# A change to a kernel

A Trainium2 kernel in Tile for eight cores. Each change is traced through the code before it is run; then its result is given, and at the end why.

## The inputs

From the reference program:

~~~python
kernel_name = 'mk_adaln_d1_jaxref_r8_2c10f5'
~~~

The reference program's inputs, by name, type and shape, before any split over the cores:

~~~text
L0_attn_hidden_states: bfloat16 [16, 256, 128]
L0_attn_Wq: bfloat16 [256, 128]
L0_attn_Wk: bfloat16 [256, 128]
L0_attn_Wv: bfloat16 [128, 128]
L0_attn_Wo: bfloat16 [128, 128]
L0_ffn_Ws: bfloat16 [128, 8]
L0_ffn_bs: bfloat16 [8]
L0_ffn_W1: bfloat16 [8, 128, 512]
L0_ffn_b1: bfloat16 [8, 512]
L0_ffn_W2: bfloat16 [8, 512, 128]
L0_ffn_b2: bfloat16 [8, 128]
L0_c: bfloat16 [16, 128]
L0_wmod: bfloat16 [128, 768]
~~~

## The kernel

This version passes the check below.

~~~python
import math
import ml_dtypes
import numpy as np
import concourse.bass as bass
from concourse import mybir
from concourse.libnrt import PhysicalAddress, get_dma_mask_from_physical, logical_to_physical_core_id
ACTF = mybir.ActivationFunctionType
ALU = mybir.AluOpType
AX = mybir.AxisListType
BF = mybir.dt.bfloat16
F32 = mybir.dt.float32
F16 = mybir.dt.float16
ALL = ("core_a", "core_b", "hbm")
ITERS = 6
NSPLIT = 2
NEARLY = 6
NDVE = 3
QKV1 = 6.0
KQ = "p"
NFILL = 10
CB = -20.0
PTB = 8.0
WTB = -19.0
BIASAT = 5
LATED = (0,)
HBANKS = [0, 1, 2, 3, 4, 5]
EBANKS = [5, 4, 3, 2, 1, 0]
W1B = 0.0
PRIO = 15.0
LAG = 3
USEP = 0
ORDER = (0, 1, 4, 2, 3, 5, 6, 7)
LATE = {"PE": 0.12, "POOL": 1.2, "DVE": 0.1, "ACT": 0.1}
LATEAT = 27.0
WINDOW = {"PE": 0.35, "POOL": 0.4, "DVE": 0.1, "ACT": 0.1}
BOOST0 = 4.0
BOOSTR = -6.0
HOW = {(0, 0): "DDPS", (0, 2): "DDPS", (1, 0): "DDPS", (1, 2): "DDPS"}
def input_shard_spec():
    return {
        "L0_attn_hidden_states": (ALL, None, None),
        "L0_c": (ALL, None),
    }
def _consts():
    p = np.arange(128)
    ident = np.eye(128, dtype=np.float32)
    tri = (p[:, None] <= p[None, :]).astype(np.float32)
    row0 = np.zeros((128, 128), np.float32)
    row0[0] = 1.0
    cb = np.concatenate([ident, tri, row0], axis=1).astype(ml_dtypes.bfloat16)
    tau = p % 16
    onehot = (tau[:, None] == np.arange(16)[None, :]).astype(np.float32)
    even = ((p % 32) < 16).astype(np.float32)
    s = [16.0 ** -(k + 1) for k in range(ITERS + 1)]
    tb = [tau * (s[k + 1] - s[k]) for k in range(ITERS - 1)] + [-tau * s[ITERS - 1]]
    tb = np.stack([tau * s[0], tau * s[1]] + tb[1:], axis=1)
    blk = (p[:, None] // 8 == np.arange(4)[None, :]).astype(np.float32)
    cf = np.concatenate([ident, even[:, None], 1.0 - even[:, None], tb, blk], axis=1).astype(np.float32)
    return cb, cf, onehot.astype(np.float16)
def _order(tasks, banks):
    last_w, readers = {}, {}
    for i, t in enumerate(tasks):
        d = set()
        for k in t["r"]:
            if k in last_w:
                d.add(last_w[k])
        for k in t["w"]:
            if k in last_w:
                d.add(last_w[k])
            d |= readers.get(k, set())
        for k in t["r"]:
            readers.setdefault(k, set()).add(i)
        for k in t["w"]:
            last_w[k] = i
            readers[k] = set()
        d.discard(i)
        t["deps"] = d
    n = len(tasks)
    tail = [0.0] * n
    succ = [[] for _ in range(n)]
    for i, t in enumerate(tasks):
        for j in t["deps"]:
            succ[j].append(i)
    for i in range(n - 1, -1, -1):
        t = tasks[i]
        tail[i] = t["dur"] + t["lat"] + max([tail[j] for j in succ[i]], default=0.0)
    users = {}
    for i, t in enumerate(tasks):
        for b in t["uses"]:
            users.setdefault(b, set()).add(i)
    where = {}
    bank_free = {b: 0.0 for bs in banks.values() for b in bs}
    holder = {}
    free, end, done = {}, {}, set()
    pe, rows = [-1], [0.0] * 4
    left = set(range(n))
    while left:
        cand = []
        for i in left:
            t = tasks[i]
            if any(j not in done for j in t["deps"]):
                continue
            st = max([t["at"], free.get(t["eng"], 0.0)] + [end[j] for j in t["deps"]])
            if t["eng"] == "PE":
                row = t["mode"]
                if row < 0 <= pe[0]:
                    st = max(st, max(rows) + 0.11)
                elif pe[0] < 0 <= row:
                    st = st + 0.11
                if row >= 0:
                    st = max(st, rows[row])
            if t["alloc"]:
                st = max(st, min(bank_free[b] for b in banks[t["alloc"][1]]))
                if st == float("inf"):
                    continue
            cand.append((st, i))
        assert cand, "no task can start"
        first = min(cand)
        eng = tasks[first[1]]["eng"]
        lim = first[0] + (LATE if first[0] > LATEAT else WINDOW).get(eng, 0.0)
        best, i = max(
            (c for c in cand if tasks[c[1]]["eng"] == eng and c[0] <= lim),
            key=lambda c: (tasks[c[1]]["prio"] or tail[c[1]] + tasks[c[1]]["boost"], -c[1]),
        )
        t = tasks[i]
        t["start"] = best
        fin = best + t["dur"]
        free[t["eng"]] = fin
        end[i] = fin + t["lat"]
        if t["eng"] == "PE":
            pe[0] = t["mode"]
            if t["mode"] >= 0:
                rows[t["mode"]] = best + 0.43
        if t["alloc"]:
            name, g = t["alloc"][:2]
            b = min(banks[g], key=lambda z: (bank_free[z], z))
            bank_free[b] = float("inf")
            where[name] = b
            t["bank"] = b
        done.add(i)
        left.discard(i)
        for nm in t["uses"]:
            users[nm].discard(i)
            if not users[nm]:
                b = where[nm]
                bank_free[b] = fin + 0.15
    return sorted(range(n), key=lambda i: (tasks[i]["start"], i))
def kernel(tc, ins, outs):
    nc = tc.nc
    x_in = ins["L0_attn_hidden_states"]
    out = outs[0]
    cb_np, cf_np, oh_np = _consts()
    cb_d = nc.inline_tensor(cb_np, name="cb_table")
    cf_d = nc.inline_tensor(cf_np, name="cf_table")
    oh_d = nc.inline_tensor(oh_np, name="oh_table")
    NF = cf_np.shape[1]
    ET = mybir.EngineType
    from contextlib import ExitStack
    with ExitStack() as ctx:
        sb = ctx.enter_context(tc.tile_pool(name="sb", bufs=1))
        BANKS = {"p": [0, 1, 2, 3, 4, 5], "o": [6, 7], "h": HBANKS, "e": EBANKS}
        bank = [
            ctx.enter_context(tc.tile_pool(name=f"bank{i}", bufs=1, space=bass.MemoryType.PSUM)) for i in range(8)
        ]
        ctx.enter_context(tc.manual_schedule(engines={ET.PE, ET.Activation, ET.DVE, ET.SP, ET.Pool}))
        names = set()
        def tile(shape, dt, name):
            assert name not in names
            names.add(name)
            return sb.tile(shape, dt, name=name)
        x = tile([128, 4, 128], BF, "x")
        cT = tile([128, 2], BF, "cT")
        cb = tile([128, 384], BF, "cb")
        wq = tile([128, 2, 128], BF, "wq")
        wkk = tile([128, 2, 128], BF, "wkk")
        wv = tile([128, 128], BF, "wv")
        wo = tile([128, 128], BF, "wo")
        wmod = tile([128, 768], BF, "wmod")
        cf = tile([128, NF], F32, "cf")
        oh = tile([128, 16], F16, "oh")
        xp = tile([128, 2, 2, 128], BF, "xp")
        ws = tile([128, 8], BF, "ws")
        bs = tile([128, 8], BF, "bs")
        b1 = tile([128, 8, 4], BF, "b1")
        b2 = tile([32, 128], BF, "b2")
        w1 = tile([128, 8, 512], BF, "w1")
        w2 = tile([128, 8, 4, 128], BF, "w2")
        ones = tile([128, 128], BF, "ones")
        neghalf = tile([128, 4], F32, "neghalf")
        vaug = tile([128, 4, 16, 9], BF, "vaug")
        every = tile([128, 2, 8, 256], BF, "every")
        dummy = tile([128, 512], BF, "dummy")
        xv = x_in[:].rearrange("b (i p) d -> p (b i) d", p=128)
        nc.sync.dma_start(out=x[:, 0:2], in_=xv[:, 0:2])
        with nc.allow_non_contiguous_dma(reason="256 elements"):
            nc.sync.dma_start(out=cT[:], in_=ins["L0_c"][:].rearrange("b d -> d b"))
        nc.sync.dma_start(out=cb[:], in_=cb_d[:, :])
        nc.sync.dma_start(out=wkk[:], in_=ins["L0_attn_Wk"][:].rearrange("(p g) i -> p g i", g=2))
        nc.sync.dma_start(out=wq[:], in_=ins["L0_attn_Wq"][:].rearrange("(p g) i -> p g i", g=2))
        nc.sync.dma_start(out=wmod[:], in_=ins["L0_wmod"][:, :])
        nc.sync.dma_start(out=x[:, 2:4], in_=xv[:, 2:4])
        nc.sync.dma_start(out=wv[:], in_=ins["L0_attn_Wv"][:, :])
        nc.gpsimd.dma_start(out=cf[:], in_=cf_d[:, :])
        nc.gpsimd.dma_start(out=wo[:], in_=ins["L0_attn_Wo"][:, :])
        steps = [tile([128, 16], F32, f"steps{k}") for k in range(ITERS)]
        for k in range(ITERS):
            nc.gpsimd.memset(steps[k][:], 16.0 ** -(k + 1))
        nc.vector.memset(ones[:], 1.0)
        nc.vector.memset(dummy[:], 0.0)
        nc.gpsimd.memset(every[:], 0.0)
        nc.vector.memset(neghalf[:], -0.5)
        nc.vector.memset(bs[:], 0.0)
        nc.vector.memset(vaug[:], 1.0)
        nc.sync.dma_start(out=xp[:], in_=x_in[:].rearrange("b (q j) d -> q b j d", j=2))
        nc.sync.dma_start(out=ws[:], in_=ins["L0_ffn_Ws"][:, :])
        nc.sync.dma_start(out=bs[0:1, :], in_=ins["L0_ffn_bs"][:].unsqueeze(0))
        nc.sync.dma_start(out=b1[:], in_=ins["L0_ffn_b1"][:].rearrange("e (p c) -> p e c", c=4))
        for i in range(4):
            nc.sync.dma_start(out=b2[8 * i : 8 * i + 8, :], in_=ins["L0_ffn_b2"][:, :])
        nc.sync.dma_start(out=oh[:], in_=oh_d[:, :])
        for h in range(2):
            nc.sync.dma_start(
                out=w1[:, 4 * h : 4 * h + 4, :],
                in_=ins["L0_ffn_W1"][:].rearrange("e d f -> d e f")[:, 4 * h : 4 * h + 4, :],
            )
            nc.sync.dma_start(
                out=w2[:, 4 * h : 4 * h + 4, :, :],
                in_=ins["L0_ffn_W2"][:].rearrange("e (p c) d -> p e c d", c=4)[:, 4 * h : 4 * h + 4],
            )
        identb = cb[:, 0:128]
        tri = cb[:, 128:256]
        row0 = cb[:, 256:384]
        identf = cf[:, 0:128]
        even = cf[:, 128:129]
        odd = cf[:, 129:130]
        tab = cf[:, 130 : 131 + ITERS]
        blk = cf[0:32, 131 + ITERS : 135 + ITERS]
        tri4 = tri.unsqueeze(1).to_broadcast([128, 4, 128])
        warm = tile([128, 1], F32, "warm")
        nc.scalar.activation(warm[:], ones[:, 0:1], ACTF.Gelu_apprx_tanh)
        hT = tile([128, 512], BF, "hT")
        qT = tile([128, 2, 512], BF, "qT")
        kF = tile([128, 2, 512], BF, "kF")
        kE = tile([128, 2, 512], BF, "kE")
        kO = tile([128, 2, 512], BF, "kO")
        yT = tile([128, 512], BF, "yT")
        x1 = tile([128, 4, 128], F32, "x1")
        h2T = tile([128, 512], BF, "h2T")
        wT = tile([128, 5, 128], BF, "wT")
        wog = tile([128, 2, 128], BF, "wog")
        modc = tile([128, 2, 2, 2], F32, "modc")
        gcol = tile([128, 2], F32, "gcol")
        g = tile([128, 2, 128], F32, "g")
        tasks = []
        P = {}
        base_boost = [0.0]
        def T(eng, dur, fn, r=(), w=(), lat=0.1, alloc=None, uses=(), at=0.0, boost=0.0, mode=-1, prio=None):
            boost = boost + base_boost[0]
            uses = list(uses)
            if alloc:
                uses.append(alloc[0])
            tasks.append(
                dict(
                    eng=eng, dur=dur, fn=fn, r=list(r), w=list(w), lat=lat, alloc=alloc, uses=uses, at=at,
                    boost=boost, mode=mode, prio=prio,
                )
            )
        def PE(fn, cols, **k):
            T("PE", max(cols / 1200.0, 0.027), fn, **k)
        def PEW(fn, cols, **k):
            T("PE", 0.03 + cols / 2400.0, fn, **k)
        def ACT(fn, cols, ap=0, **k):
            T("ACT", 0.05 + cols / 1200.0 + 0.093 * ap, fn, **k)
        def DVE(fn, cols, rate=960.0, fix=0.068, **k):
            T("DVE", fix + cols / rate, fn, **k)
        def POOL(fn, dur, **k):
            T("POOL", dur, fn, **k)
        for key, when in (
            ("x0", 2.65), ("cT", 2.7), ("cb", 3.1), ("wk", 3.3), ("wq", 3.5), ("wmod", 4.1), ("x1in", 4.4), ("wv", 4.6),
            ("cf", 3.6), ("wo", 4.6), ("xp", 6.0), ("ws", 6.0), ("bs", 6.0), ("b1", 6.5), ("b2", 6.5), ("oh", 6.5),
            ("w1a", 9.0), ("w2a", 10.6), ("w1b", 12.2), ("w2b", 13.8),
        ):
            T("dma_" + key, 0.0, None, w=[key], at=when, lat=0.0)
        def layernorm(tag, src, srckeys, b, k, dst, dkey):
            mv = tile([128, 2, 2], F32, f"mv{tag}")
            st = tile([128, 2, 6], F32, f"st{tag}")
            ve = tile([128, 2], F32, f"ve{tag}")
            rs = tile([128, 2], F32, f"rs{tag}")
            xh = tile([128, 2, 128], BF, f"xh{tag}")
            for i in range(2):
                DVE(lambda i=i: nc.vector.bn_stats(st[:, i, :], src[:, i, :]), 128, r=srckeys, w=[f"st{tag}{i}"])
            for i in range(2):
                DVE(lambda i=i: nc.vector.bn_aggr(mv[:, i, :], st[:, i, :]), 7, r=[f"st{tag}{i}"], w=[f"mv{tag}{i}"])
            mvk = [f"mv{tag}0", f"mv{tag}1"]
            DVE(
                lambda: nc.vector.tensor_scalar(ve[:], mv[:, :, 1], 1e-5, None, op0=ALU.add),
                2, r=mvk, w=[f"ve{tag}"],
            )
            POOL(
                lambda: nc.gpsimd.tensor_tensor(rs[:], ve[:], neghalf[:, 0:2], op=ALU.pow),
                0.67, r=[f"ve{tag}"], w=[f"rs{tag}"],
            )
            for i in range(2):
                DVE(
                    lambda i=i: nc.vector.tensor_scalar(
                        xh[:, i, :], src[:, i, :], mv[:, i, 0:1], rs[:, i : i + 1], op0=ALU.subtract, op1=ALU.mult
                    ),
                    128, fix=0.11, r=[f"rs{tag}"] + srckeys, w=[f"xh{tag}{i}"],
                )
            def tr():
                for i in range(2):
                    nc.tensor.transpose(P[f"tp{tag}"][:, i * 128 : (i + 1) * 128], xh[:, i, :], identb)
            PE(tr, 256, r=[f"xh{tag}0", f"xh{tag}1", "cb"], w=[f"tp{tag}"], alloc=(f"tp{tag}", "o", [128, 256], BF))
            ACT(
                lambda: nc.scalar.activation(
                    dst[:, b * 256 : (b + 1) * 256],
                    P[f"tp{tag}"][:],
                    ACTF.Identity,
                    scale=modc[:, k, 1, b : b + 1],
                    bias=modc[:, k, 0, b : b + 1],
                ),
                256, ap=2, r=[f"tp{tag}", "modc"], w=[dkey], uses=[f"tp{tag}"],
            )
        th = tile([128, 2], F32, "th")
        sT = tile([128, 2], BF, "sT")
        ACT(lambda: nc.scalar.activation(th[:], cT[:], ACTF.Tanh, scale=0.5), 2, r=["cT"], w=["th"])
        DVE(
            lambda: nc.vector.scalar_tensor_tensor(
                out=sT[:], in0=th[:], scalar=1.0, in1=cT[:], op0=ALU.add, op1=ALU.mult
            ),
            2, r=["th", "cT"], w=["sT"],
        )
        def wtr():
            for i, src in enumerate((wq[:, 0, :], wq[:, 1, :], wkk[:, 0, :], wkk[:, 1, :])):
                nc.tensor.transpose(P["wps"][:, i, :], src, identb)
        PE(wtr, 512, r=["wq", "wk", "cb"], w=["wps"], alloc=("wps", "p", [128, 4, 128], BF))
        ACT(
            lambda: nc.scalar.copy(
                wT[:, 0:4, :].rearrange("p (m h) c -> p m (h c)", h=2).rearrange("p m (q s) -> p m q s", s=2),
                P["wps"][:].rearrange("p (m s) q -> p m q s", s=2),
            ),
            512, r=["wps"], w=["wT"], uses=["wps"],
        )
        PE(
            lambda: nc.tensor.transpose(P["wvps"][:], wv[:], identb),
            128, r=["wv", "cb"], w=["wvps"], alloc=("wvps", "p", [128, 128], BF),
        )
        ACT(lambda: nc.scalar.copy(wT[:, 4, :], P["wvps"][:]), 128, r=["wvps"], w=["wvT"], uses=["wvps"])
        def modmm():
            for jj, j in enumerate((0, 1, 3, 4, 2)):
                nc.tensor.matmul(
                    P["mod"][:, jj, :], lhsT=wmod[:, j * 128 : (j + 1) * 128], rhs=sT[:], start=True, stop=True
                )
        PE(modmm, 300, r=["wmod", "sT"], w=["mod"], alloc=("mod", "o", [128, 5, 2], F32))
        def modcopy():
            mp = P["mod"][:, 0:4, :].rearrange("p (k s) b -> p k s b", s=2)
            nc.vector.tensor_scalar(modc[:, :, 0, :], mp[:, :, 0, :], 0.5, None, op0=ALU.mult)
            nc.vector.tensor_scalar(modc[:, :, 1, :], mp[:, :, 1, :], 0.5, 1.0, op0=ALU.mult, op1=ALU.add)
        DVE(modcopy, 70, r=["mod"], w=["modc"], uses=["mod"])
        layernorm("a0", x[:, 0:2, :], ["x0"], 0, 0, hT, "hT0")
        layernorm("a1", x[:, 2:4, :], ["x1in"], 1, 0, hT, "hT1")
        gsc = tile([128, 2], F32, "gsc")
        gmc = tile([128, 2], F32, "gmc")
        def gate_cols():
            nc.vector.tensor_scalar(gsc[:], P["mod"][:, 4, :], 0.0, -0.5, op0=ALU.is_ge, op1=ALU.add)
            nc.vector.tensor_tensor(gmc[:], gsc[:], P["mod"][:, 4, :], op=ALU.mult)
            nc.vector.scalar_tensor_tensor(gcol[:], in0=gmc[:], scalar=0.25, in1=gsc[:], op0=ALU.max, op1=ALU.mult)
        DVE(gate_cols, 300, r=["mod"], w=["gcol"], uses=["mod"])
        wg = tile([128, 2, 128], BF, "wg")
        def wgate():
            for b in range(2):
                nc.vector.tensor_scalar(wg[:, b, :], wo[:], gcol[:, b : b + 1], 2.0, op0=ALU.mult, op1=ALU.mult)
        DVE(wgate, 250, r=["gcol", "wo"], w=["wg"], boost=10.0)
        def wgtr():
            for b in range(2):
                nc.tensor.transpose(P["wops"][:, b, :], wg[:, b, :], identb)
        PE(wgtr, 256, r=["wg", "cb"], w=["wops"], boost=10.0, alloc=("wops", "p", [128, 2, 128], BF))
        ACT(lambda: nc.scalar.copy(wog[:], P["wops"][:]), 256, r=["wops"], w=["wog"], boost=10.0, uses=["wops"])
        def grow():
            for b in range(2):
                nc.tensor.matmul(
                    P["g_ps"][:, b, :],
                    lhsT=sT[:, b : b + 1].to_broadcast([128, 128]),
                    rhs=wmod[:, 640:768],
                    start=True,
                    stop=True,
                )
        gsb = tile([128, 2, 128], F32, "gsb")
        gs = tile([128, 2, 128], F32, "gs")
        gm = tile([128, 2, 128], F32, "gm")
        PE(grow, 256, r=["sT", "wmod"], w=["g_ps"], alloc=("g_ps", "p", [128, 2, 128], F32))
        ACT(lambda: nc.scalar.copy(gsb[:], P["g_ps"][:]), 256, r=["g_ps"], w=["gsb"], uses=["g_ps"])
        POOL(
            lambda: nc.gpsimd.tensor_scalar(gs[:], gsb[:], 0.0, -0.5, op0=ALU.is_ge, op1=ALU.add),
            1.03, r=["gsb"], w=["gs"],
        )
        POOL(lambda: nc.gpsimd.tensor_tensor(gm[:], gs[:], gsb[:], op=ALU.mult), 0.7, r=["gs", "gsb"], w=["gm"])
        POOL(
            lambda: nc.gpsimd.tensor_scalar(gm[:], gm[:], 0.25, 2.0, op0=ALU.max, op1=ALU.mult), 1.03, r=[], w=["gm"]
        )
        POOL(lambda: nc.gpsimd.tensor_tensor(g[:], gm[:], gs[:], op=ALU.mult), 0.7, r=["gs", "gm"], w=["g"])
        b1f = tile([128, 8, 4], F32, "b1f")
        POOL(lambda: nc.gpsimd.tensor_copy(b1f[:], b1[:]), 0.15, r=["b1"], w=["b1f"])
        w2g = tile([128, 8 - NEARLY, 2, 4, 128], BF, "w2g")
        def gated_layers(e):
            i = e - NEARLY
            for b in range(2):
                POOL(
                    lambda b=b: nc.gpsimd.tensor_tensor(
                        w2g[:, i, b], w2[:, e], g[:, b, :].unsqueeze(1).to_broadcast([128, 4, 128]), op=ALU.mult
                    ),
                    1.11, r=["w2a" if e < 4 else "w2b", "g"], w=[f"w2g{e}{b}"], boost=-9,
                )
        for e in range(NEARLY, 8):
            gated_layers(e)
        b2g = tile([32, 2, 128], F32, "b2g")
        b2k = tile([32, 4, 128], BF, "b2k")
        POOL(
            lambda: nc.gpsimd.tensor_tensor(
                b2g[:], b2[:].unsqueeze(1).to_broadcast([32, 2, 128]), g[0:32], op=ALU.mult
            ),
            0.62, r=["b2", "g"], w=["b2g"], boost=-30,
        )
        POOL(
            lambda: nc.gpsimd.tensor_tensor(
                b2k[:].rearrange("p (b j) d -> p b j d", j=2), b2g[:].unsqueeze(2).to_broadcast([32, 2, 2, 128]),
                blk.rearrange("p (b j) -> p b j", j=2).unsqueeze(3).to_broadcast([32, 2, 2, 128]), op=ALU.mult,
            ),
            1.1, r=["b2g", "cf"], w=["b2k"], boost=-30,
        )
        UNITS = ((0, 0), (0, 1), (1, 1))
        A = {}
        AVN = {}
        def attention(b):
            cols = slice(b * 256, (b + 1) * 256)
            def kmm():
                for gg in range(2):
                    nc.tensor.matmul(
                        P[f"k{b}"][:, gg, :], lhsT=wT[:, 2 + gg, :], rhs=hT[:, cols], start=True, stop=True
                    )
            def qmm():
                for gg in range(2):
                    nc.tensor.matmul(P[f"q{b}"][:, gg, :], lhsT=wT[:, gg, :], rhs=hT[:, cols], start=True, stop=True)
            mid = base_boost[0]
            base_boost[0] = max(mid, QKV1)
            PE(kmm, 512, r=["wT", f"hT{b}"], w=[f"k{b}"], alloc=(f"k{b}", KQ, [128, 2, 256], F32))
            PE(qmm, 512, r=["wT", f"hT{b}"], w=[f"q{b}"], alloc=(f"q{b}", KQ, [128, 2, 256], F32))
            ACT(lambda: nc.scalar.copy(kF[:, :, cols], P[f"k{b}"][:]), 512, r=[f"k{b}"], w=[f"kF{b}"], uses=[f"k{b}"])
            ACT(
                lambda: nc.scalar.activation(qT[:, :, cols], P[f"q{b}"][:], ACTF.Copy, scale=0.25),
                512, r=[f"q{b}"], w=[f"qT{b}"], uses=[f"q{b}"],
            )
            for nm, kk, col in (("kE", kE, even), ("kO", kO, odd)):
                DVE(
                    lambda kk=kk, col=col: nc.vector.tensor_scalar(
                        kk[:, :, cols], kF[:, :, cols], col, None, op0=ALU.mult
                    ),
                    512, rate=3840.0, fix=0.13, r=[f"kF{b}", "cf"], w=[f"{nm}{b}"],
                )
            def vmm():
                for i in range(2):
                    nc.tensor.matmul(
                        P[f"v{b}"][:, i, :, :].rearrange("p h e -> p (h e)"),
                        lhsT=hT[:, b * 256 + i * 128 : b * 256 + (i + 1) * 128],
                        rhs=wT[:, 4, :],
                        start=True,
                        stop=True,
                    )
            PE(vmm, 256, r=["wvT", f"hT{b}"], w=[f"v{b}"], alloc=(f"v{b}", "o", [128, 2, 16, 8], F32))
            DVE(
                lambda: nc.vector.tensor_copy(vaug[:, 2 * b : 2 * b + 2, :, 0:8], P[f"v{b}"][:]),
                256, r=[f"v{b}"], w=[f"va{b}"], uses=[f"v{b}"],
            )
            base_boost[0] = mid
            def unit(u, r):
                si, ti = UNITS[u]
                key = f"s{b}{u}{r}"
                def smm():
                    for hh in range(4):
                        gg, par = hh // 2, hh % 2
                        nc.tensor.matmul(
                            P[key][:, hh, :],
                            lhsT=(kE, kO)[par][32 * r : 32 * r + 32, gg, b * 256 + si * 128 : b * 256 + (si + 1) * 128],
                            rhs=qT[32 * r : 32 * r + 32, gg, b * 256 + ti * 128 : b * 256 + (ti + 1) * 128],
                            start=True,
                            stop=True,
                        )
                T(
                    "PE", 0.06, smm, r=[f"kE{b}", f"kO{b}", f"qT{b}"], w=[key], lat=0.47,
                    alloc=(key, "p", [128, 4, 128], F32), mode=r,
                )
                a = tile([128, 4, 128], BF, f"A{b}{u}{r}")
                A[b, u, r] = a
                ak = f"A{b}{u}{r}"
                how = "A" if si != ti else HOW[(b, u)][r]
                sq = lambda: nc.scalar.activation(a[:], P[key][:], ACTF.Square, bias=1.0)
                if how == "A":
                    ACT(sq, 512, r=[key], w=[ak], uses=[key])
                elif how in "DP":
                    ACT(sq, 512, r=[key], w=[ak + "r"], uses=[key])
                    if how == "D":
                        DVE(
                            lambda: nc.vector.tensor_tensor(a[:], a[:], tri4, op=ALU.mult),
                            512, rate=1920.0, r=[ak + "r", "cb"], w=[ak],
                        )
                    else:
                        POOL(
                            lambda: nc.gpsimd.tensor_tensor(a[:], a[:], tri4, op=ALU.mult),
                            1.107, r=[ak + "r", "cb"], w=[ak],
                        )
                else:
                    DVE(
                        lambda: nc.vector.scalar_tensor_tensor(
                            a[:], in0=P[key][:], scalar=1.0, in1=tri4, op0=ALU.add, op1=ALU.mult
                        ),
                        512, r=[key, "cb"], w=[ak + "r"], uses=[key],
                    )
                    if how == "S":
                        DVE(
                            lambda: nc.vector.tensor_tensor(a[:], a[:], a[:], op=ALU.mult),
                            512, rate=1920.0, r=[ak + "r"], w=[ak],
                        )
                    else:
                        POOL(
                            lambda: nc.gpsimd.tensor_tensor(a[:], a[:], a[:], op=ALU.mult),
                            1.107, r=[ak + "r"], w=[ak],
                        )
            def attend(ti):
                nm = f"av{b}{ti}"
                srcs = ((0, 0),) if ti == 0 else ((1, 0), (2, 1))
                def init():
                    avf = P[nm][:].rearrange("p h e -> p (h e)")
                    for n, (u, si) in enumerate(srcs):
                        nc.tensor.matmul(
                            avf,
                            lhsT=tri if si == ti else ones[:],
                            rhs=vaug[:, 2 * b + si, :, :].rearrange("p h e -> p (h e)"),
                            start=n == 0,
                            stop=False,
                            skip_group_check=True,
                        )
                    AVN[nm] = len(srcs)
                def avmm(u, si):
                    if nm not in AVN:
                        init()
                    AVN[nm] -= 1
                    for r in range(4):
                        for hh in range(4):
                            head = (hh // 2) * 8 + 2 * r + hh % 2
                            nc.tensor.matmul(
                                P[nm][:, head, :],
                                lhsT=A[b, u, r][:, hh, :],
                                rhs=vaug[:, 2 * b + si, head, :],
                                start=False,
                                stop=AVN[nm] == 0 and r == 3 and hh == 3,
                                skip_group_check=True,
                            )
                parts = []
                for n, (u, si) in enumerate(srcs[::-1]):
                    key = f"{nm}_{u}"
                    T(
                        "PE", 0.43 + (0.12 * len(srcs) if n == 0 else 0), lambda u=u, si=si: avmm(u, si),
                        r=["cb", f"va{b}"] + [f"A{b}{u}{r}" for r in range(4)] + parts, w=[key],
                        alloc=(nm, "o", [128, 16, 9], F32) if n == 0 else None, uses=[nm] if n else [], boost=2.0,
                    )
                    parts.append(key)
                dn = tile([128, 16], F32, f"dn{b}{ti}")
                rc = tile([128, 16], F32, f"rc{b}{ti}")
                y = tile([128, 16, 8], BF, f"y{b}{ti}")
                DVE(
                    lambda: nc.vector.tensor_scalar(dn[:], P[nm][:, :, 8], 2e-12, None, op0=ALU.add),
                    16, r=parts, w=[f"dn{b}{ti}"], uses=[nm], lat=0.13,
                )
                DVE(lambda: nc.vector.reciprocal(rc[:], dn[:]), 100, r=[f"dn{b}{ti}"], w=[f"rc{b}{ti}"], lat=0.13)
                DVE(
                    lambda: nc.vector.tensor_tensor(
                        y[:], P[nm][:, :, 0:8], rc[:].unsqueeze(2).to_broadcast([128, 16, 8]), op=ALU.mult
                    ),
                    128, r=[f"rc{b}{ti}"] + parts, w=[f"y{b}{ti}"], uses=[nm],
                )
                PE(
                    lambda: nc.tensor.transpose(P[f"yt{b}{ti}"][:], y[:].rearrange("p h e -> p (h e)"), identb),
                    128, r=[f"y{b}{ti}", "cb"], w=[f"yt{b}{ti}"], alloc=(f"yt{b}{ti}", "o", [128, 128], BF),
                )
                ACT(
                    lambda: nc.scalar.copy(yT[:, b * 256 + ti * 128 : b * 256 + (ti + 1) * 128], P[f"yt{b}{ti}"][:]),
                    128, r=[f"yt{b}{ti}"], w=[f"yT{b}{ti}"], uses=[f"yt{b}{ti}"],
                )
            for r in range(4):
                unit(0, r)
            for r in range(4):
                unit(2, r)
            for r in range(4):
                unit(1, r)
            attend(0)
            attend(1)
            def omm():
                yv = yT[:, b * 256 : (b + 1) * 256].rearrange("p (q j) -> p j q", j=2)
                for j in range(2):
                    nc.tensor.matmul(P[f"o{b}"][:, j, :], lhsT=yv[:, j, :], rhs=wog[:, b, :], start=True, stop=True)
            PE(
                omm, 256, r=[f"yT{b}0", f"yT{b}1", "wog"], w=[f"o{b}"], alloc=(f"o{b}", "o", [128, 2, 128], F32)
            )
            x1b = x1[:, 2 * b : 2 * b + 2, :]
            DVE(
                lambda: nc.vector.tensor_tensor(x1b, P[f"o{b}"][:], xp[:, b, :, :], op=ALU.add),
                256, r=[f"o{b}", "xp"], w=[f"x1_{b}"], uses=[f"o{b}"],
            )
            layernorm(f"b{b}", x1b, [f"x1_{b}"], b, 1, h2T, f"h2T{b}")
        PR = [tile([128, 2, 8, 16], F32, f"pr{b}") for b in range(2)]
        pT = tile([128, 512], F32, "pT")
        def router(b):
            def lmm():
                l_ps = P[f"l{b}"]
                nc.tensor.matmul(
                    l_ps[:],
                    lhsT=row0,
                    rhs=bs[:].unsqueeze(1).to_broadcast([128, 2, 8]),
                    start=True,
                    stop=False,
                    skip_group_check=True,
                )
                for j in range(2):
                    nc.tensor.matmul(
                        l_ps[:, j, :],
                        lhsT=h2T[:, (2 * b + j) * 128 : (2 * b + j + 1) * 128],
                        rhs=ws[:],
                        start=False,
                        stop=j == 1,
                        skip_group_check=True,
                    )
            PE(lmm, 120, r=["cb", "bs", "ws", f"h2T{b}"], w=[f"l{b}"], alloc=(f"l{b}", "o", [128, 2, 8], F32))
            lm = tile([128, 2], F32, f"lm{b}")
            ls = tile([128, 2, 8], F32, f"ls{b}")
            t = tile([128, 2, 8], F32, f"t{b}")
            es = tile([128, 2], F32, f"es{b}")
            er = tile([128, 2], F32, f"er{b}")
            DVE(
                lambda: nc.vector.reduce_max(lm[:], P[f"l{b}"][:], axis=AX.X),
                16, r=[f"l{b}"], w=[f"lm{b}"], uses=[f"l{b}"], lat=0.13,
            )
            DVE(
                lambda: nc.vector.tensor_tensor(
                    ls[:], P[f"l{b}"][:], lm[:].unsqueeze(2).to_broadcast([128, 2, 8]), op=ALU.subtract
                ),
                16, r=[f"l{b}", f"lm{b}"], w=[f"ls{b}"], uses=[f"l{b}"],
            )
            ACT(
                lambda: nc.scalar.activation(t[:], ls[:], ACTF.Tanh, scale=0.25), 16, r=[f"ls{b}"], w=[f"t{b}"]
            )
            es_ = [tile([128, 2, 8], F32, f"e{n}{b}") for n in range(4)]
            pr = PR[b]
            DVE(
                lambda: nc.vector.tensor_scalar(es_[0][:], t[:], -1.0, 1.0, op0=ALU.mult, op1=ALU.add),
                16, r=[f"t{b}"], w=[f"e0{b}"], lat=0.13,
            )
            DVE(lambda: nc.vector.reciprocal(es_[1][:], es_[0][:]), 100, r=[f"e0{b}"], w=[f"e1{b}"], lat=0.13)
            DVE(
                lambda: nc.vector.scalar_tensor_tensor(
                    es_[2][:], in0=t[:], scalar=1.0, in1=es_[1][:], op0=ALU.add, op1=ALU.mult
                ),
                16, r=[f"t{b}", f"e1{b}"], w=[f"e2{b}"], lat=0.13,
            )
            for j in range(2):
                DVE(
                    lambda j=j: nc.vector.scalar_tensor_tensor(
                        es_[3][:, j, :], in0=es_[2][:, j, :], scalar=1.0, in1=es_[2][:, j, :], op0=ALU.mult,
                        op1=ALU.mult, accum_out=es[:, j : j + 1],
                    ),
                    16, r=[f"e2{b}"], w=[f"e3{b}{j}"], lat=0.13,
                )
            DVE(lambda: nc.vector.reciprocal(er[:], es[:]), 10, r=[f"e3{b}0", f"e3{b}1"], w=[f"er{b}"], lat=0.13)
            for j in range(2):
                DVE(
                    lambda j=j: nc.vector.tensor_scalar(
                        pr[:, j], es_[3][:, j, :].unsqueeze(2).to_broadcast([128, 8, 16]), er[:, j : j + 1], None,
                        op0=ALU.mult,
                    ),
                    128, r=[f"er{b}"], w=[f"p{b}{j}"],
                )
            def ptr():
                for j in range(2):
                    nc.tensor.transpose(
                        P[f"pT{b}"][:, j * 128 : (j + 1) * 128], pr[:, j, :, :].rearrange("p e t -> p (e t)"), identf
                    )
            PE(ptr, 500, r=[f"p{b}0", f"p{b}1", "cf"], w=[f"pT{b}"], alloc=(f"pT{b}", "o", [128, 256], F32), boost=PTB)
            DVE(
                lambda: nc.vector.tensor_copy(pT[:, b * 256 : (b + 1) * 256], P[f"pT{b}"][:]),
                256, r=[f"pT{b}"], w=[f"pTs{b}"], uses=[f"pT{b}"], boost=PTB,
            )
        base_boost[0] = BOOST0
        attention(0)
        base_boost[0] = BOOSTR
        router(0)
        base_boost[0] = 0.0
        attention(1)
        router(1)
        pall = tile([128, 512], F32, "pall")
        thr_all = tile([128, 8], F32, "thr_all")
        fin = tile([128, 4, 128], BF, "fin")
        oe = tile([128, NEARLY, 4, 128], BF, "oe")
        sc = tile([128, 8, 4, 128], BF, "sc")
        wgt = tile([128, 4, 8], F32, "wgt")
        sel = tile([128, 4, 8], F32, "sel")
        with tc.collective(
            replica_groups=[list(range(8))], shared_outs=[pall[:], thr_all[:], every[:]], sems=4
        ) as cc:
            s0, s1, s2, s3 = cc.sems
            INC = []
            def send_p(b):
                cols = slice(256 * b, 256 * b + 256)
                INC.append(
                    cc.remote_dma_broadcast_einops(
                        pall[:, cols], pT[:, cols], remote_sem=s0, rearrange="R (S q) c -> S (R q) c", sizes={"q": 16}
                    )
                )
                if b:
                    cc.wait_inc(s0, sum(INC), acquire=[pall[:]])
            POOL(lambda: send_p(0), 0.1, r=["pTs0"], w=["pall0"], lat=0.0, boost=30)
            POOL(lambda: send_p(1), 0.1, r=["pTs1", "pall0"], w=["pall"], lat=1.7, boost=30)
            S = {"thr": tab[:, 0:1]}
            junk = tile([128, 512], F32, "junk")
            def count(it):
                cnt = tile([128, 1], F16, f"cnt{it}")
                with nc.allow_low_precision(reason="counts up to 512 are exact in fp16"):
                    nc.vector.tensor_scalar(
                        junk[:], pall[:], S["thr"], 0.0, op0=ALU.is_ge, op1=ALU.add, accum_out=cnt[:]
                    )
                S["cnt"] = cnt
            def total(it):
                nc.tensor.matmul(
                    P[f"c{it}"][:], lhsT=S["cnt"][:].to_broadcast([128, 128]), rhs=oh[:], start=True, stop=True
                )
            def narrow(it):
                nxt = tile([128, 1], F32, f"thr{it + 1}")
                jk = tile([128, 16], F32, f"jk{it}")
                nc.vector.scalar_tensor_tensor(
                    jk[:], in0=P[f"c{it}"][:], scalar=511.5, in1=steps[it][:], op0=ALU.is_ge, op1=ALU.mult,
                    accum_out=nxt[:],
                )
                S["thr"] = nxt[:]
            def rebase(it):
                if it == 0:
                    nc.vector.tensor_copy(steps[0][:, 0:1], tab[:, 1:2])
                else:
                    nc.vector.tensor_tensor(steps[it][:, 0:1], S["thr"], tab[:, it + 1 : it + 2], op=ALU.add)
            DVE(lambda: rebase(0), 1, r=["cf"], w=["rb0"])
            for it in range(ITERS):
                DVE(lambda it=it: count(it), 512, fix=0.13, r=["pall", f"th{it}"], w=[f"cnt{it}"], boost=50)
                T(
                    "PE", 0.1, lambda it=it: total(it), r=[f"cnt{it}", "oh"], w=[f"c{it}"],
                    alloc=(f"c{it}", "o", [128, 16], F32), boost=50,
                )
                DVE(
                    lambda it=it: narrow(it), 16, r=[f"c{it}", f"rb{it}"], w=[f"th{it + 1}"], uses=[f"c{it}"], boost=50,
                    lat=0.13,
                )
                if it + 1 < ITERS:
                    DVE(lambda it=it: rebase(it + 1), 1, r=[f"th{it + 1}", f"cnt{it + 1}"], w=[f"rb{it + 1}"], boost=50)
            def send_thr():
                inc = cc.remote_dma_broadcast_einops(
                    thr_all[:].unsqueeze(2), S["thr"], remote_sem=s1, repeat="R p f -> S p R f"
                )
                cc.wait_inc(s1, inc, acquire=[thr_all[:]])
            POOL(send_thr, 0.1, r=[f"th{ITERS}"], w=["thr"], lat=1.3, boost=50)
            def weights(b):
                p0 = PR[b][:, :, :, 0]
                sb_ = sel[:, 2 * b : 2 * b + 2, :]
                nc.vector.tensor_tensor(sb_, p0, thr_all[:].unsqueeze(1).to_broadcast([128, 2, 8]), op=ALU.is_ge)
                nc.vector.tensor_tensor(wgt[:, 2 * b : 2 * b + 2, :], sb_, p0, op=ALU.mult)
            for b in range(2):
                T("DVE", 0.25, lambda b=b: weights(b), r=["thr", f"p{b}0", f"p{b}1"], w=[f"wgt{b}"], boost=50 - b)
            wgtb = tile([128, 32], BF, "wgtb")
            wgtT = tile([32, 128], BF, "wgtT")
            DVE(lambda: nc.vector.tensor_copy(wgtb[:], wgt[:].rearrange("p i e -> p (i e)")), 32, r=["wgt0", "wgt1"], w=["wgtb"], boost=-8.0)
            PEW(
                lambda: nc.tensor.matmul(P["wT"][:], lhsT=wgtb[:], rhs=identb, start=True, stop=True),
                128, r=["wgtb", "cb"], w=["wTp"], alloc=("wT", "o", [32, 128], F32),
            )
            DVE(lambda: nc.vector.tensor_copy(wgtT[:], P["wT"][:]), 128, r=["wTp"], w=["wgtT"], uses=["wT"], boost=WTB)
            units = [(e, 0, 2) for e in range(NSPLIT)] + [(e, 2, 2) for e in range(NSPLIT)]
            units += [(e, 0, 4) for e in range(NSPLIT, 8)]
            def combine(b):
                cn = f"comb{b}"
                ii = slice(2 * b, 2 * b + 2)
                bb = -1.0 * b + CB
                for e in range(8):
                    if e == 7 and b in LATED:
                        DVE(
                            lambda: nc.vector.tensor_tensor(
                                sc[:, 7, ii], P[f"oe{late[7]}"][:, ii], wgt[:, ii, 7].unsqueeze(2).to_broadcast([128, 2, 128]),
                                op=ALU.mult,
                            ),
                            256, r=[f"wgt{b}"] + [f"oe{late[7]}c{c}" for c in range(4)],
                            w=[f"sc7_{2 * b}", f"sc7_{2 * b + 1}"], uses=[f"oe{late[7]}"], boost=bb + 2.0,
                        )
                        continue
                    if e >= NEARLY:
                        for j in range(2):
                            ACT(
                                lambda e=e, j=j: nc.scalar.activation(
                                    sc[:, e, 2 * b + j, :], P[f"oe{late[e]}"][:, 2 * b + j, :], ACTF.Copy,
                                    scale=wgt[:, 2 * b + j, e : e + 1],
                                ),
                                128, ap=1, r=[f"wgt{b}"] + [f"oe{late[e]}c{c}" for c in range(4)],
                                w=[f"sc{e}_{2 * b + j}"], uses=[f"oe{late[e]}"], boost=bb,
                            )
                        continue
                    def scale(e=e):
                        (nc.vector if e < NDVE else nc.gpsimd).tensor_tensor(
                            sc[:, e, ii], oe[:, e, ii], wgt[:, ii, e].unsqueeze(2).to_broadcast([128, 2, 128]),
                            op=ALU.mult,
                        )
                    rk = [f"wgt{b}"] + [f"oes{e}_{i}" for i in (2 * b, 2 * b + 1)]
                    wk = [f"sc{e}_{i}" for i in (2 * b, 2 * b + 1)]
                    if e < NDVE:
                        DVE(scale, 256, r=rk, w=wk, boost=bb)
                    else:
                        POOL(scale, 0.55, r=rk, w=wk, boost=bb)
                parts = []
                for n, e in enumerate(ORDER):
                    if n == BIASAT:
                        PEW(
                            lambda: nc.tensor.matmul(
                                P[cn][:].rearrange("p i d -> p (i d)"), lhsT=wgtT[:],
                                rhs=b2k[:, ii].rearrange("p i d -> p (i d)"), start=False, stop=False,
                            ),
                            256, r=["wgtT", "b2k", f"{cn}_0"], w=[cn + "b"], uses=[cn], boost=bb,
                        )
                        parts.append(cn + "b")
                    PEW(
                        lambda n=n, e=e: nc.tensor.matmul(
                            P[cn][:], lhsT=identb, rhs=sc[:, e, ii], start=n == 0, stop=n == 7
                        ),
                        256, r=["cb", f"sc{e}_{2 * b}", f"sc{e}_{2 * b + 1}"] + parts[-1:], w=[f"{cn}_{n}"],
                        uses=[cn] if n else [], alloc=None if n else (cn, "o", [128, 2, 128], F32), boost=bb,
                    )
                    parts.append(f"{cn}_{n}")
                DVE(
                    lambda: nc.vector.tensor_tensor(fin[:, ii, :], P[cn][:], x1[:, ii, :], op=ALU.add),
                    256, r=parts + [f"x1_{b}"], w=[f"fin{2 * b}", f"fin{2 * b + 1}"], uses=[cn], boost=bb,
                )
            def unit_ffn(n_u, e, i0, n):
                first = sum(u[2] for u in units[:n_u])
                half = "w1a" if e < 4 else "w1b"
                hk = [f"h2T{b}" for b in range(2) if i0 <= 2 * b < i0 + n]
                H = tile([128, 4, n * 128], BF, f"H{n_u}")
                on = f"oe{n_u}"
                for c in range(4):
                    hn = f"h{n_u}_{c}"
                    def w1mm(c=c, hn=hn):
                        nc.tensor.matmul(
                            P[hn][:],
                            lhsT=w1[:, e, :].rearrange("d (f c) -> d c f", c=4)[:, c, :],
                            rhs=h2T[:, i0 * 128 : (i0 + n) * 128],
                            start=True,
                            stop=True,
                        )
                    def gelu(c=c, hn=hn):
                        nc.scalar.activation(
                            H[:, c, :], P[hn][:], ACTF.Gelu_apprx_tanh, bias=b1f[:, e, c : c + 1]
                        )
                    def w2mm(c=c):
                        for i in range(n):
                            nc.tensor.matmul(
                                P[on][:, i, :],
                                lhsT=H[:, c, i * 128 : (i + 1) * 128],
                                rhs=w2g[:, e - NEARLY, i // 2, c, :] if e >= NEARLY else w2[:, e, c, :],
                                start=c == 0 and i == 0,
                                stop=i == n - 1 and c == 3,
                                skip_group_check=True,
                            )
                    bo = -0.3 * n_u
                    slot = first + c * n / 4
                    pr1 = PRIO - 0.57 * slot if n_u >= USEP else None
                    pr2 = PRIO - 0.57 * (slot + LAG) if n_u >= USEP else None
                    PEW(w1mm, n * 128, boost=bo + W1B, prio=pr1, r=[half] + hk, w=[hn], alloc=(hn, "h", [128, n * 128], F32))
                    ACT(gelu, n * 128, ap=1, boost=bo, prio=pr1, r=[hn, "b1f"], w=[f"H{n_u}_{c}"], uses=[hn])
                    w2k = [f"w2g{e}0", f"w2g{e}1"] if e >= NEARLY else ["w2a" if e < 4 else "w2b"]
                    PEW(
                        w2mm, boost=bo, prio=pr2, cols=n * 128, r=[f"H{n_u}_{c}"] + w2k + ([on + "c0"] if c else []),
                        w=[f"{on}c{c}"], alloc=(on, "e", [128, n, 128], F32) if c == 0 else None,
                        uses=[on] if c else [],
                    )
                allc = [f"{on}c{c}" for c in range(4)]
                if e < NEARLY:
                    for i in range(i0, i0 + n, 2):
                        DVE(
                            lambda i=i: nc.vector.tensor_tensor(
                                oe[:, e, i : i + 2, :], P[on][:, i - i0 : i - i0 + 2, :],
                                g[:, i // 2, :].unsqueeze(1).to_broadcast([128, 2, 128]), op=ALU.mult,
                            ),
                            256, r=allc + ["g"], w=[f"oes{e}_{i}", f"oes{e}_{i + 1}"], uses=[on],
                        )
            n_u = 0
            late = {}
            for e, i0, n in units:
                unit_ffn(n_u, e, i0, n)
                late[e] = n_u
                n_u += 1
            for b in range(2):
                combine(b)
            def send_out():
                for arm in tc.SwitchCoreId([ET.Pool], n=256):
                    rank = arm.logical % 8
                    chip = arm.logical - rank
                    phys = [logical_to_physical_core_id(chip + r, arm.node_id_4) for r in range(8)]
                    root = PhysicalAddress.from_phys(phys[0], node_id=arm.node_id_4)
                    masks = [get_dma_mask_from_physical(p, phys[0]) for p in phys]
                    for b in range(2):
                        cc.remote_dma(
                            every[:, b, rank, :],
                            fin[:, 2 * b : 2 * b + 2, :].rearrange("p i d -> p (i d)"),
                            remote_sem=(s2, s3)[b],
                            pid=root.pnc,
                            routing_id=root.rid,
                            dma_engine_mask=masks[rank],
                        )
                    if rank == 0:
                        for b in range(2):
                            cc.wait_inc((s2, s3)[b], sum(m.bit_count() for m in masks), acquire=[every[:, b]])
            POOL(send_out, 0.1, r=[f"fin{i}" for i in range(4)], w=["every"], lat=3.0)
            for k in range(NFILL):
                T(
                    "PE", 0.25, lambda k=k: nc.tensor.matmul(
                        P[f"fill{k}"][:], lhsT=ones[:], rhs=dummy[:], start=True, stop=True
                    ),
                    r=["y11"], w=[f"fill{k}"], alloc=(f"fill{k}", "p", [128, 512], F32), boost=-100.0,
                )
            for i in _order(tasks, BANKS):
                t = tasks[i]
                if t["alloc"]:
                    name, _, shape, dt = t["alloc"]
                    P[name] = bank[t["bank"]].tile(shape, dt, name=name, tag="t")
                if t["fn"]:
                    t["fn"]()
        ov = out[:].rearrange("(r b) (q j) d -> b q r (j d)", r=8, j=2)
        for b in range(2):
            nc.sync.dma_start(out=ov[b], in_=every[:, b])
~~~

## The check

Each version is built for the chip and then run in the instruction-level simulator with its race detector on. The run must end, and the outputs must be finite and agree with the reference within bounds. A version can fail by a data race, a semaphore race, a deadlock, NaN or inf, wrong values, a read of memory that it has not written, or a refusal by the build. The simulator fills memory that was never written with NaN and refuses most reads of bytes that still belong to an earlier tile. Tile gives a tile its slot at its first write; tiles of one tag take their slots in the order in which the code first writes them, while other ready work may be reordered; a deadlock over slots is found when the kernel is built.

## Change 1, to the kernel above

~~~diff
--- before.py
+++ after.py
@@ -207,7 +207,6 @@
             nc.gpsimd.memset(steps[k][:], 16.0 ** -(k + 1))
         nc.vector.memset(ones[:], 1.0)
         nc.vector.memset(dummy[:], 0.0)
-        nc.gpsimd.memset(every[:], 0.0)
         nc.vector.memset(neghalf[:], -0.5)
         nc.vector.memset(bs[:], 0.0)
         nc.vector.memset(vaug[:], 1.0)
~~~

### Trace

1. The diff has one hunk. It deletes `nc.gpsimd.memset(every[:], 0.0)`. The buffer is `every`, tile `[128, 2, 8, 256]` in BF, pool `sb`, `bufs=1`, its own name as tag: 2*8*256 = 4096 elements, 8192 bytes per partition. No PSUM bank, semaphore, shape or index changes.

2. Which lines still touch `every`? A search by name gives four places: the `tile(...)` line; `shared_outs=[pall[:], thr_all[:], every[:]]`; inside `send_out`, `cc.remote_dma(every[:, b, rank, :], fin[...], ...)` with `cc.wait_inc((s2, s3)[b], ..., acquire=[every[:, b]])`; and the final `nc.sync.dma_start(out=ov[b], in_=every[:, b])`. The memset was the only write made by a core's own compute engine.

3. Can the tile still obtain a slot and build? `pall` and `thr_all` are declared by `tile(...)`, listed in `shared_outs`, filled only by remote broadcasts, and then read by `count` and `weights`. Neither has a memset. `every` now has the same form: it is listed in `shared_outs` and named as a remote destination. The pool has one buffer per name, so no other tile waits for this slot. Nothing printed points to a refusal or a slot cycle.

4. Does losing the memset disturb an ordering? It stood on the Pool queue after the `steps` memsets and before the compute tasks. Its removal takes away a local writer, so there is one fewer access that could conflict with an arriving remote write. It raised no semaphore in the printed code, and no explicit wait referred to it. The waits on s2 and s3 count only `sum(m.bit_count() for m in masks)`, which comes from the remote DMAs. The semaphore arithmetic is untouched.

5. Who writes each byte, core by core? In `send_out`, `rank = arm.logical % 8`, and `root` is always built from `phys[0]`. For rank 0, b = 0: destination `every[:, 0, 0, :]` on core 0. For rank 3: `every[:, 0, 3, :]` and `every[:, 1, 3, :]`, both on core 0. For rank 7: `every[:, 0, 7, :]` and `every[:, 1, 7, :]`, again on core 0. Each piece is 2*128 = 256 elements, which matches the last dimension.

6. Coverage on core 0: eight ranks times two b times 256 elements is 4096, the whole tile. `if rank == 0:` then waits on both semaphores and acquires `every[:, 0]` and `every[:, 1]`. The closing DMAs on core 0 therefore read only bytes that have landed; the Trainium skill (DMA: Bandwidth & Descriptors) says the full completion increment is what shows the data is there. Core 0 closes without the memset.

7. Coverage on cores 1 to 7: `pid=root.pnc` and `routing_id=root.rid` send every piece to core 0. No rank addresses core 3's `every`, for example. Before the change the memset supplied zeros to all 4096 elements there. After it, the count of written bytes in that buffer on those seven cores is zero.

8. Do cores 1 to 7 read it? The last loop, `for b in range(2): nc.sync.dma_start(out=ov[b], in_=every[:, b])`, stands outside the `SwitchCoreId` arms and has no rank condition. Each core runs both DMAs. Core 3 reads all 8192 bytes per partition of its own `every` and stores them through `ov`, whose `r=8` covers its entire output.

9. What value is read? The check states that never-written memory is filled with NaN. The tile is the sole holder of its bytes, so this is unwritten fill, not an earlier tile's data. The DMA has no arithmetic to remove a NaN, so cores 1 to 7 would store NaN across their outputs. No compute engine reads `every`, so the NaN first shows on the output path.

10. Could the non-root outputs go unexamined? With the passing code they are all zero, so the comparison with the reference evidently cannot demand full values from them, and may look at core 0 alone. How per-core outputs are gathered is not printed. Yet the check demands that outputs be finite, and zeroing a buffer that core 0 overwrites completely serves only those seven cores.

11. Weighing: build, slots, semaphores and core 0 all close. The one finding holds on every schedule: seven cores copy unwritten SBUF to their outputs. The fill makes this appear as NaN in an output; a direct refusal of the unwritten read is the nearest alternative, and a pass remains possible if only core 0 is inspected. The forecast is a failure by NaN.

Verdict before the run: it produces NaN or inf (chance of passing: 15 in 100).

### Result

The version read memory that it had not written, or went out of bounds.

~~~text
concourse.bass_interp.WorkerFailure: Worker process crashed during simulation: 2 (exit code 1), 3 (exit code 1), 4 (exit code 1), 5 (exit code 1), 6 (exit code 1), 7 (exit code 1), 8 (exit code 1)
Worker 2 raised RuntimeError: Attempt to read data for sbuf tensor every_143 (id: 26) accessed memory that's uninitialized
(The other workers' errors are in this exception's `raised`, and on stderr.)
~~~

## Why change 1 failed

Another version passed the same check. Against the failing version:

~~~diff
--- before.py
+++ after.py
@@ -210,6 +210,7 @@
         nc.vector.memset(neghalf[:], -0.5)
         nc.vector.memset(bs[:], 0.0)
         nc.vector.memset(vaug[:], 1.0)
+        nc.vector.memset(every[:].rearrange("p b r f -> p (b r f)").bitcast(F32), 0.0)
         nc.sync.dma_start(out=xp[:], in_=x_in[:].rearrange("b (q j) d -> q b j d", j=2))
         nc.sync.dma_start(out=ws[:], in_=ins["L0_ffn_Ws"][:, :])
         nc.sync.dma_start(out=bs[0:1, :], in_=ins["L0_ffn_bs"][:].unsqueeze(0))
~~~

The closing loop `nc.sync.dma_start(out=ov[b], in_=every[:, b])` has no rank condition, so every core reads its whole `every`. In `send_out`, however, each core's two `cc.remote_dma` calls take `pid=root.pnc` and `routing_id=root.rid`, with `root` built from `phys[0]`. All 8 ranks times 2 batches times 256 elements, 4096 per partition, land on rank 0's copy. On the other seven cores the deleted `nc.gpsimd.memset(every[:], 0.0)` was the only writer. There the output DMA reads bytes that nothing wrote, and the simulator refuses it: `sbuf tensor every_143 ... accessed memory that's uninitialized`. Workers 2 to 8 failed, seven of them; worker 1 is likely rank 0. The message does not name the reading instruction, but that loop is the only local read of `every`.

The deciding rule comes from the message and the check; who writes where comes from the code.

The repair's `nc.vector.memset(every[:].rearrange("p b r f -> p (b r f)").bitcast(F32), 0.0)` writes 2048 fp32 zeros per partition, the same 8192 bytes. It gives those reads defined bytes, but seven cores still output zeros, not results. Since that passes, only the checker likely objects: on a chip (not run) those cores would copy whatever SBUF held, and rank 0's data would be untouched.

The trace in hindsight. The cause was reached, but the form foretold was not the one reported. Steps 7 and 8 decided it: seven cores have no writer, and the final loop reads on every core.

Step 9, "cores 1 to 7 would store NaN across their outputs", is false: the read itself was refused. Step 11's "a failure by NaN" falls with it; its "nearest alternative", a refusal of the unwritten read, is what happened.

Step 6, "then waits on both semaphores", is false: `cc.wait_inc` only declares the gain, and the later reads of `every[:, b]` wait for it. Its conclusion stands.

Step 10 guessed about how outputs are gathered. The result settles that the unwritten read fails regardless; the passing zeros suggest, without proving, that only rank 0's values matter.

To carry over. When a change drops the initial fill of a buffer that remote DMAs later write, list which cores receive those writes and which cores read the buffer. If nothing else writes the buffer there, a core that reads without receiving has lost its only writer, and where an ordinary DMA reads it from SBUF, as here, the simulator refuses that read itself.
